# A change to a kernel

A Trainium2 kernel in raw Bass. Each change is traced through the code before it is run; then its result is given, and at the end why.

## The inputs

From the reference program:

~~~python
kernel_name = 'mk_vit_tower_cls_d1_tok_img1024_r4_30b0de'
~~~

The reference program's inputs, by name, type and shape:

~~~text
x: float32 [64, 3, 96, 96]
cls_tok: float32 [1, 1, 256]
L0_tok_W_lin: float32 [256, 768]
L0_tok_b_lin: float32 [256]
L0_tok_class_token: float32 [1, 1, 256]
L0_tok_position_embeddings: float32 [1, 37, 256]
L0_attn_W_up: float32 [256, 1024]
L0_attn_conv_w: float32 [4, 512]
L0_attn_conv_b: float32 [512]
L0_attn_Wq: float32 [128, 4, 4]
L0_attn_Wk: float32 [128, 4, 4]
L0_attn_Wv: float32 [128, 4, 4]
L0_attn_W_ig: float32 [1536, 4]
L0_attn_b_ig: float32 [4]
L0_attn_W_fg: float32 [1536, 4]
L0_attn_b_fg: float32 [4]
L0_attn_norm_w: float32 [512]
L0_attn_skip: float32 [512]
L0_attn_W_down: float32 [512, 256]
L0_ffn_gate_w: float32 [256, 32]
L0_ffn_shared_gate_w: float32 [256, 512]
L0_ffn_shared_up_w: float32 [256, 512]
L0_ffn_shared_down_w: float32 [512, 256]
L0_ffn_routed_gate_w: float32 [32, 256, 512]
L0_ffn_routed_up_w: float32 [32, 256, 512]
L0_ffn_routed_down_w: float32 [32, 512, 256]
~~~

## The kernel

This version passes the check below. Parts that the changes do not touch are left out, as marked.

~~~python
from contextlib import ExitStack
from collections import namedtuple
import numpy as np
import concourse.bass as bass
from concourse import mybir
B, C, HW, P = 64, 3, 96, 16
HP = HW // P
N = HP * HP
S = N + 2
F = C * P * P
D = 256
INNER, NH, PH, PD = 512, 4, 128, 4
TAPS = 4
I = 512
E = 32
T = B * S
GS = 8
G = B // GS
GT = GS * S
TS = 3
R = TS * S
NT = -(-GS // TS)
TILES = G * NT
SHORT = GT - (NT - 1) * R
KF, KD, KI = F // 128, D // 128, INNER // 128
SLOT = 128
EXTRA = (T - 1) // (SLOT + 1)
DW = D + 4
WCOLS = 2 * KD * I + KI * D
# ... lines 30 to 36 left out
def height(j):
    return SHORT if j == NT - 1 else R
def columns(j):
    return slice(j * R, j * R + height(j))
PAIRS = [(slice(0, 2), R), (slice(2, NT), SHORT)]
def groups_phase(nc, block, patches, w_lin, pos, cols, w_up, conv, chan, wq, wk, wv, wvt, w_gates, b_gates,
# ... lines 43 to 45 left out
    fb, ab, mb = banks[0:2], banks[2:6], banks[6:8]
    with ExitStack() as ctx:
        def sb(name, shape, dt=f32):
            return ctx.enter_context(nc.sbuf_tensor(name, shape, dt))
        def sem(name):
            return ctx.enter_context(nc.semaphore(name))
# ... lines 52 to 58 left out
        xn = sb("xn", [R, NT, D])
        xn_hi = sb("xn_hi", [128, KD, GT], f32r)
        xn_lo = sb("xn_lo", [128, KD, GT], f32r)
# ... lines 62 to 64 left out
        h_rows = sb("h_rows", [R, 2, NT, D])
# ... lines 66 to 76 left out
        sd_w = sb("sd_w", [128, KI, D])
# ... lines 78 to 98 left out
        g_mix = sb("g_mix", [R, NT, 2 * NH])
        gl = sb("gl", [R, NT, 2 * NH])
        fabs = sb("fabs", [R, NT, NH])
        fexp = sb("fexp", [R, NT, NH])
        fln = sb("fln", [R, NT, NH])
        logf = sb("logf", [R, NT, NH])
        fsum = sb("fsum", [R, NT, NH])
        a_gate = sb("a_gate", [R, AT])
        top_gate = sb("top_gate", [AT, R])
        top_parts = sb("top_parts", [AT, R], f32r)
        cw = sb("cw", [R, NT, NH, R])
        m_d = sb("m_d", [R, NT, NH])
        exp_md = sb("exp_md", [R, NT, NH])
        norm = sb("norm", [R, NT, NH])
        norm2 = sb("norm2", [R, NT, NH])
        o = sb("o", [R, NT, NH, 128])
        stats_h = sb("stats_h", [R, NT, NH, 6])
        mv_h = sb("mv_h", [R, NT, NH, 2])
        var_h = sb("var_h", [R, NT, NH])
        rstd_h = sb("rstd_h", [R, NT, NH])
        square_h = sb("square_h", [R, NT, NH])
        hst = sb("hst", [128, KI, GT])
        att_t = sb("att_t", [128, KD, GT])
        h2 = sb("h2", [R, 2, NT, D])
        stats2 = sb("stats2", [R, NT, 6])
        mv2 = sb("mv2", [R, NT, 2])
        rstd2 = sb("rstd2", [R, NT])
        xn2 = sb("xn2", [R, NT, D])
        xn2_hi = sb("xn2_hi", [128, KD, GT], f32r)
        xn2_lo = sb("xn2_lo", [128, KD, GT], f32r)
        logits = sb("logits", [R, NT, E])
        top = sb("top", [R, NT, 8])
        top_i = sb("top_i", [R, NT, 8], u32)
        top_f = sb("top_f", [R, NT])
        tanh_s = sb("tanh_s", [R, NT])
        score = sb("score", [R, NT])
# ... lines 135 to 141 stand in the diff
        late = sb("late", [R, NT])
        spot_f = sb("spot_f", [R, NT])
        chosen = sb("chosen", [R, E])
        blank = act_t[:, 0, 0:DW]
        unlisted = act_t[:, 1, 0:EXTRA].bitcast(mybir.dt.int32)
        def within(buffer, pattern, at, shape):
            flat = buffer[:].rearrange(pattern)
            names = "abc"[:len(shape)]
            sizes = {c: n for c, n in zip(names[:-1], shape[:-1])}
            size = int(np.prod(shape))
            return flat[:, at:at + size].rearrange(f"p ({' '.join(names)}) -> p {' '.join(names)}", **sizes)
        up_raw = within(xm, "p a k s t -> p (a k s t)", 0, [KD, 2 * INNER])
        route_raw = within(silu_g, "p k n -> p (k n)", 0, [KD, E])
        q_raw = within(q_t, "p h j t -> p (h j t)", 0, [KI, 128])
        k_raw = within(q_t, "p h j t -> p (h j t)", KI * 128, [KI, 128])
        v_raw = within(att_t, "p k n -> p (k n)", 0, [KI, 128])
        g_raw = within(att_t, "p k n -> p (k n)", KI * 128, [3, KI, 2 * NH])
        up_t = x_act[:, 1].rearrange("p k n -> p (k n)")[:, 0:KI * D].rearrange("p (k d) -> p k d", k=KI)
        pick_raw = o[0:AT].rearrange("p j h d -> p (j h d)")[:, 0:NT * NH * R].rearrange("p (g t) -> p g t", t=R)
        s_w_emb = sem("s_w_emb")
        s_w_front = sem("s_w_front")
        s_w_att = sem("s_w_att")
        s_w_ffn = sem("s_w_ffn")
        s_const = sem("s_const")
        s_prep_mm = sem("s_prep_mm")
        s_prep = sem("s_prep")
        s_patch = sem("s_patch")
        s_emb_mm = sem("s_emb_mm")
        s_ht = sem("s_ht")
        s_h_mm = sem("s_h_mm")
        s_hrows = sem("s_hrows")
        s_st1 = sem("s_st1")
        s_mv1 = sem("s_mv1")
        s_ve1 = sem("s_ve1")
        s_rstd1 = sem("s_rstd1")
        s_xn = sem("s_xn")
# ... lines 178 to 220 left out
        s_sq = sem("s_sq")
        s_last = sem("s_last")
        s_hn = sem("s_hn")
        s_hn_act = sem("s_hn_act")
        s_skip = sem("s_skip")
        s_hnt_mm = sem("s_hnt_mm")
        s_hmix = sem("s_hmix")
        s_hst = sem("s_hst")
        s_wd_mm = sem("s_wd_mm")
        s_att = sem("s_att")
        s_at_mm = sem("s_at_mm")
        s_h2 = sem("s_h2")
        s_st2 = sem("s_st2")
        s_mv2 = sem("s_mv2")
        s_ve2 = sem("s_ve2")
        s_rstd2 = sem("s_rstd2")
        s_xn2 = sem("s_xn2")
        s_xn2t_mm = sem("s_xn2t_mm")
        s_xn2t = sem("s_xn2t")
        s_xn2l = sem("s_xn2l")
        s_rt_mm = sem("s_rt_mm")
        s_lgt = sem("s_lgt")
        s_top = sem("s_top")
        s_topi = sem("s_topi")
        s_hot = sem("s_hot")
        s_ts = sem("s_ts")
        s_score = sem("s_score")
        s_xs = sem("s_xs")
        s_xs_out = sort.s_xs_out
        s_rank_mm = sem("s_rank_mm")
        s_own = sem("s_own")
        s_spot = sem("s_spot")
        s_past = sem("s_past")
        s_id = sort.s_id
        s_blank = sem("s_blank")
        s_zone = sem("s_zone")
# ... lines 257 to 264 stand in the diff
        sort.borrow(cw, o)
        CONV = KI * (TAPS - 1)
        CONSTS = 12 + 2 * TS
        def wait(eng, semaphore, value):
            if value > 0:
                eng.wait_ge(semaphore, value)
        def pipeline(eng, step):
            def group(g):
                return Group(g, g % 2) if 0 <= g < G else None
            for n in range(G):
                step(group(n), group(n - 1), group(n - 2), group(n - 3))
        near, next_last, last = (Group(n, n % 2) for n in range(G - 3, G))
        def rank_bank(m):
            return {G - 2: fb[0], G - 1: ab[0]}.get(m.n, mb[1])
        def xn2_banks(m):
            return fb if m.n >= G - 2 else mb
        def by_act(n):
            return (NT - 1) * NH * n
        def by_dve(n):
            return n
        @block.sync
        def _(sp):
            sp.dma_start(lin_w[:], w_lin).then_inc(s_w_emb, 16)
            def load_patches(f):
                wait(sp, s_emb_mm, KD * f.n)
                src = patches[f.n:f.n + 1].rearrange("g p (k n) -> p (g k) n", k=KF)
                sp.dma_start(patch[:], src).then_inc(s_patch, 16)
            load_patches(Group(0, 0))
            for dst, src in [(pos_t, pos), (col_t, cols)]:
                sp.dma_start(dst[:], src).then_inc(s_w_emb, 16)
            for dst, src in [(up_raw, w_up), (conv_t[:], conv), (chan_t[:], chan)]:
                sp.dma_start(dst, src).then_inc(s_w_front, 16)
            def clear_zones():
                sp.wait_ge(s_blank, 4)
                for zone, row in [(dram.x_zone, D), (dram.b_zone, DW)]:
                    sp.dma_start(zone.rearrange("(e p) d -> p e d", p=SLOT),
                                 blank[:, 0:row].unsqueeze(1).broadcast_to([SLOT, E, row])).then_inc(s_zone, 16)
                sp.dma_start(dram.listed.rearrange("(p k) o -> p (k o)", p=SLOT), unlisted).then_inc(s_zone, 16)
            def xs_out(m):
                sp.wait_ge(s_xs, NT * m.n + NT)
                for b, (tiles, rows) in enumerate(PAIRS):
                    at = m.n * GT + 2 * b * R
                    dst = dram.xs[at:at + rows * (tiles.stop - tiles.start), :]
                    sp.dma_start(dst.rearrange("(j p) d -> p j d", p=rows), xs_rows[0:rows, tiles, :]).then_inc(s_xs_out, 16)
            def base_out(m):
                sp.wait_ge(s_base, 2 * m.n + 2)
                for b, (tiles, rows) in enumerate(PAIRS):
                    at = m.n * GT + 2 * b * R
                    dst = dram.base[at:at + rows * (tiles.stop - tiles.start), :]
                    sp.dma_start(dst.rearrange("(j p) d -> p j d", p=rows), base_rows[0:rows, tiles, 0:D]).then_inc(s_base_out, 16)
# ... lines 315 to 323 left out
            xs_out(near)
            base_out(near)
# ... lines 326 to 337 left out
        def _(pool):
# ... lines 339 to 372 left out
            pool.memset(base_rows[:, :, D:], 0.0).then_inc(s_blank, 1)
            pool.wait_ge(s_blank, 3)
            pool.memset(blank[:, D:D + 1].bitcast(mybir.dt.int32), NOWHERE).then_inc(s_blank, 1)
# ... lines 376 to 386 left out
            def rstd_h_of(a, j):
                pool.wait_ge(s_varh, NT * a.n + j + 1)
                n = height(j)
# ... lines 390 to 398 left out
            def number(m):
                wait(pool, s_base_out, 32 * m.n)
                wait(pool, sort.s_b_put, 16 * NT * m.n)
                pool.tensor_copy(base_rows[:, :, D:D + 1].bitcast(mybir.dt.int32),
# ... lines 403 to 415 left out
            step(None, last, next_last, near)
# ... lines 417 to 422 left out
        def _(act):
# ... lines 424 to 428 left out
            for dst, src in [(down_w[:], w_down), (route_raw, w_route), (sgu_raw[:, 0], w_sgu[:, 0]), (sgu_raw[:, 1], w_sgu[:, 1]),
                             (sd_w[:], w_sd)]:
                act.dma_start(dst, src).then_inc(s_w_ffn, 16)
            def copy(dst, src):
                return act.activation(dst, src, ACT.Copy)
            def split_up():
                act.wait_ge(s_w_front, 3 * 16)
                for z in range(2):
                    half = slice(z * INNER, (z + 1) * INNER)
                    copy(up_hi[:, :, half], up_raw[:, :, half]).then_inc(s_split, 1)
            def split_shared():
                act.wait_ge(s_w_ffn, 5 * 16)
                for c in range(KD):
                    copy(sgu_hi[:, c, :], sgu_raw[:, c]).then_inc(s_split, 1)
                copy(route_w[:, :, 0:E], route_raw).then_inc(s_split, 1)
            def h_rows_of(f):
                for b, (tiles, rows) in enumerate(PAIRS):
                    act.wait_ge(s_h_mm, 2 * f.n + b + 1)
                    dst = h_rows[0:rows, f.p, tiles, :].rearrange("p j d -> p (j d)")
                    copy(dst, fb[b][0:rows, 0:dst.shape[-1]]).then_inc(s_hrows, 1)
            def xn_t_of(f):
                for c in range(KD):
                    act.wait_ge(s_xnt_mm, KD * f.n + c + 1)
                    copy(xn_hi[:, c, :], fb[c][:, 0:GT]).then_inc(s_xnt, 1)
            def xm_of(f, k):
# ... lines 454 to 456 left out
                act.activation(y[:, k].rearrange("p s t -> p (s t)"), fb[k % 2][:, 0:GT], ACT.Identity,
                               bias=conv_t[:, k, TAPS:TAPS + 1], scale=conv_t[:, k, TAPS - 1:TAPS])
                copy(xm[:, f.p, k].rearrange("p s t -> p (s t)"), fb[k % 2][:, 0:GT]).then_inc(s_xm, 1)
            def silu_z_of(f, k):
# ... lines 461 to 464 left out
                act.activation(silu_z[:, f.p, k, :], fb[k % 2][:, 0:GT], ACT.Silu).then_inc(s_sz, 1)
            def mixed_gates(f, bank):
# ... lines 467 to 469 left out
                copy(g_parts[:, 0:short], bank[0:R, GT:GT + short])
                copy(g_parts[0:SHORT, short:], bank[0:SHORT, GT + short:GT + 4 * NH * NT]).then_inc(s_gp, 1)
# ... lines 472 to 477 left out
            def q_of(a):
                for h in range(NH):
# ... lines 480 to 483 left out
                    act.activation(q_t[:, h, NT - 1, 2 * NH:2 * NH + SHORT], ab[h][:, full:GT], ACT.Copy,
                                   scale=float(INNER // NH) ** -0.5).then_inc(s_q, 1)
            def c_t_of(a, j):
                act.wait_ge(s_c_mm, NT * a.n + j + 1)
                n, w = height(j), height(j) + 2 * NH
                copy(c_t[0:n, j, :, 0:w],
# ... lines 490 to 498 left out
            def v_of(a, j):
                act.wait_ge(s_v_mm, NT * a.n + j + 1)
                n = height(j)
                copy(v[0:n, j, :].rearrange("p (h d) -> p h d", h=NH)[:, :, 0:LAST],
# ... lines 503 to 509 left out
            def decay(a, j):
                n = height(j)
                act.wait_ge(s_b_mm, NT * a.n + j + 1)
                for h in range(NH):
                    g = NH * j + h
                    act.activation(cw[0:n, j, h, 0:n], ab[j][0:n, h * n:(h + 1) * n], ACT.Exp,
                                   bias=a_gate[0:n, g:g + 1]).then_inc(s_dmat, 1)
            def exp_m_d(a):
                act.wait_ge(s_md, a.n + 1)
                act.activation(exp_md[:], m_d[:], ACT.Exp).then_inc(s_expmd, 1)
            def head_norm(a, j):
                n = height(j)
                act.wait_ge(s_rstdh, NT * a.n + j + 1)
                for h in range(NH):
                    act.activation(o[0:n, j, h, 0:LAST], ab[j][0:n, h * 128:h * 128 + LAST], ACT.Copy,
                                   scale=rstd_h[0:n, j, h:h + 1]).then_inc(s_hn_act, 1)
            def att_t_of(a, halves=range(KD)):
                for c in halves:
                    act.wait_ge(s_wd_mm, KD * a.n + c + 1)
                    copy(att_t[:, c, :], ab[c][:, 0:GT]).then_inc(s_att, 1)
            def xn2_t_of(m):
                for c in range(KD):
                    act.wait_ge(s_xn2t_mm, KD * m.n + c + 1)
                    copy(xn2_hi[:, c, :], xn2_banks(m)[c][:, 0:GT]).then_inc(s_xn2t, 1)
            def tanh_score(m):
                act.wait_ge(s_top, NT * m.n + NT)
                act.activation(tanh_s[:], top[:, :, 0], ACT.Tanh, scale=0.5).then_inc(s_ts, 1)
            def score_rows(m):
                act.wait_ge(s_score, m.n + 1)
                wait(act, s_xs_out, 32 * m.n)
                wait(act, sort.s_x_put, 16 * NT * m.n)
                for j in range(NT):
                    n = height(j)
                    act.activation(xs_rows[0:n, j, :], xn2[0:n, j, :], ACT.Copy,
                                   scale=score[0:n, j:j + 1]).then_inc(s_xs, 1)
            def silu_g_of(m, k):
# ... lines 546 to 555 stand in the diff
                if f: h_rows_of(f)
                if a:
                    c_t_of(a, 0)
                    c_t_of(a, 1)
                    c_t_of(a, 2)
                    if a.n == 0: mixed_gates(a, mb[0])
                    v_of(a, 0)
                    exp_f(a)
                if f: xn_t_of(f)
                if a:
                    log_f(a)
                    v_of(a, 1)
                    v_of(a, 2)
                if m: xn2_t_of(m)
                if f:
                    xm_of(f, 0)
                    xm_of(f, 1)
                    xm_of(f, 2)
                if a and a.n > 0: skip_of(a)
                if f: xm_of(f, 3)
                if a:
                    decay(a, 0)
                    decay(a, 1)
                    decay(a, 2)
                    exp_m_d(a)
                    if a.n == 0: skip_of(a)
                if m:
                    tanh_score(m)
                    silu_g_of(m, 0)
                    silu_g_of(m, 1)
                if f: silu_z_of(f, 0)
                if f and f.n != 1: x_act_of(f, 0)
                if m: silu_g_of(m, 2)
                if f: silu_z_of(f, 1)
                if m: silu_g_of(m, 3)
                if f and f.n != 1: x_act_of(f, 1)
                if m: score_rows(m)
                if a: head_norm(a, 0)
                if f: silu_z_of(f, 2)
                if a: head_norm(a, 1)
                if f: silu_z_of(f, 3)
# ... lines 597 to 603 stand in the diff
            f, a, m = last, next_last, near
            q_of(a)
            h_rows_of(f)
            c_t_of(a, 0)
            c_t_of(a, 1)
            c_t_of(a, 2)
            v_of(a, 0)
            exp_f(a)
            log_f(a)
            v_of(a, 1)
            xn_t_of(f)
            v_of(a, 2)
            xn2_t_of(m)
            decay(a, 0)
            decay(a, 1)
            xm_of(f, 0)
            decay(a, 2)
            xm_of(f, 1)
            exp_m_d(a)
            tanh_score(m)
            silu_g_of(m, 0)
            skip_of(a)
            xm_of(f, 2)
            head_norm(a, 0)
            xm_of(f, 3)
            silu_g_of(m, 1)
            head_norm(a, 1)
            silu_z_of(f, 0)
            silu_z_of(f, 1)
            silu_z_of(f, 2)
            silu_z_of(f, 3)
            silu_g_of(m, 2)
            score_rows(m)
            att_t_of(a)
# ... lines 638 to 644 stand in the diff
            c_t_of(a, 1)
            c_t_of(a, 2)
            v_of(a, 0)
            exp_f(a)
            log_f(a)
# ... lines 650 to 656 stand in the diff
            exp_m_d(a)
            tanh_score(m)
            skip_of(a)
            silu_g_of(m, 0)
            head_norm(a, 0)
            silu_g_of(m, 1)
            head_norm(a, 1)
# ... lines 664 to 672 stand in the diff
                split(0, 0)
                tanh_score(m)
                silu_g_of(m, 0)
                score_rows(m)
                silu_g_of(m, 1)
                split(0, 1)
                silu_g_of(m, 2)
# ... lines 680 to 686 stand in the diff
            dve.wait_ge(s_w_emb, 3 * 16)
            for c in range(KD):
                dve.tensor_scalar(posb[:, c, :], pos_t[:, c, 1:], col_t[:, c, 0:1], None,
                                  ALU.add).then_inc(s_prep, 1)
                dve.tensor_copy(h_t[:, c, :, 0], col_t[:, c, 2:3].broadcast_to([128, GS])).then_inc(s_prep, 1)
                dve.tensor_scalar(h_t[:, c, :, 1], pos_t[:, c, 0:1].broadcast_to([128, GS]),
                                  col_t[:, c, 1:2], None, ALU.add).then_inc(s_prep, 1)
            dve.wait_ge(s_prep, 6)
            def split_up(z):
                half = slice(z * INNER, (z + 1) * INNER)
                dve.wait_ge(s_split, z + 1)
                dve.tensor_tensor(up_lo[:, :, half], up_raw[:, :, half], up_hi[:, :, half].bitcast(f32),
                                  ALU.subtract).then_inc(s_prep, 1)
            def split_shared():
                for c in range(KD):
                    dve.wait_ge(s_split, 2 + c + 1)
                    dve.tensor_tensor(sgu_lo[:, c, :], sgu_raw[:, c], sgu_hi[:, c, :].bitcast(f32),
                                      ALU.subtract).then_inc(s_prep, 1)
                dve.wait_ge(s_split, 5)
                dve.tensor_tensor(route_w[:, :, E:], route_raw, route_w[:, :, 0:E].bitcast(f32),
                                  ALU.subtract).then_inc(s_prep, 1)
            def merge_weights():
                dve.wait_ge(s_prep_mm, 1)
                dve.tensor_copy(score_w[:].rearrange("p h d -> p (h d)"), ab[0][:, :]).then_inc(s_prep, 1)
                dve.wait_ge(s_prep_mm, 2)
                dve.tensor_copy(gx_w[:].rearrange("p h g -> p (h g)"), ab[1][:, 0:32]).then_inc(s_prep, 1)
                dve.tensor_copy(gm_w[:].rearrange("p h g -> p (h g)"), ab[1][:, 32:64]).then_inc(s_prep, 1)
                dve.wait_ge(s_prep, 11)
                dve.tensor_copy(q_t[:, :, :, 0:2 * NH], gx_w[:].unsqueeze(2).broadcast_to([128, NH, NT, 2 * NH])
                                ).then_inc(s_prep, 1)
                dve.tensor_copy(ident_r[:], ident[:]).then_inc(s_prep, 1)
            def turn_up():
                for b in range(2):
                    dve.wait_ge(s_prep_mm, 3 + b)
                    dve.tensor_copy(up_t[:, 2 * b:2 * b + 2, :].rearrange("p k d -> p (k d)"),
                                    mb[b][:, :]).then_inc(s_prep, 1)
            def mixed_gate_weights():
                dve.wait_ge(s_prep_mm, 5)
                made = mb[1][:, 0:KD * 2 * NH].rearrange("p (c g) -> p c g", c=KD)
# ... lines 726 to 748 left out
            def ln1_stats(f):
                for j in range(NT):
                    if j % 2 == 0:
                        dve.wait_ge(s_hrows, 2 * f.n + j // 2 + 1)
                    n = height(j)
                    dve.bn_stats(stats1[0:n, j, :], h_rows[0:n, f.p, j, :]).then_inc(s_st1, 1)
                for j in range(NT):
                    dve.wait_ge(s_st1, NT * f.n + j + 1)
                    n = height(j)
                    dve.bn_aggr(mv1[0:n, j, :], stats1[0:n, j, :]).then_inc(s_mv1, 1)
            def xn_of(f):
                dve.wait_ge(s_rstd1, f.n + 1)
                for j in range(NT):
                    n = height(j)
                    dve.tensor_scalar(xn[0:n, j, :], h_rows[0:n, f.p, j, :], mv1[0:n, j, 0:1], rstd1[0:n, j:j + 1],
                                      ALU.subtract, ALU.mult).then_inc(s_xn, 1)
            def xn_lo_of(f):
                for c in range(KD):
                    dve.wait_ge(s_xnt, KD * f.n + c + 1)
                    dve.tensor_tensor(xn_lo[:, c, :], fb[c][:, 0:GT], xn_hi[:, c, :].bitcast(f32),
# ... lines 769 to 818 left out
            def weigh(a, j):
                dve.wait_ge(s_dmat, NH * (NT * a.n + j + 1))
                n = height(j)
# ... lines 822 to 829 left out
            def norm_2(a, b):
                tiles, rows = PAIRS[b]
# ... lines 832 to 834 left out
                for j in range(NT)[tiles]:
                    dve.wait_ge(s_pv_mm, NT * a.n + j + 1)
                    dve.tensor_copy(norm[0:rows, j, :], ab[j][0:rows, LAST:512:128]).then_inc(s_nc, 1)
                dve.wait_ge(s_nc, NT * a.n + tiles.stop)
                these, squared = norm[0:rows, tiles], norm2[0:rows, tiles]
                dve.scalar_tensor_tensor(these, these, -1.0, these, ALU.mult, ALU.max).then_inc(s_norm, 1)
                dve.wait_ge(s_norm, done + 1)
                dve.tensor_tensor(these, these, exp_md[0:rows, tiles], ALU.max).then_inc(s_norm, 1)
# ... lines 843 to 847 left out
            def head_stats(a, j):
                n = height(j)
# ... lines 850 to 855 left out
            def head_var(a, j):
                n = height(j)
# ... lines 858 to 865 left out
            def last_channel(a, j):
                n = height(j)
# ... lines 868 to 870 left out
            def head_norm(a, j):
                n = height(j)
# ... lines 873 to 877 left out
            def state(a):
                dve.wait_ge(s_skip, NH * a.n + NH)
                for h in range(NH):
                    if h == 0:
                        dve.wait_ge(s_hnt_mm, a.n + 1)
                    dve.scalar_tensor_tensor(hst[:, h, :], ab[h][:, 0:GT], chan_t[:, h, 0:1], hst[:, h, :],
# ... lines 884 to 887 left out
            def att_t_of(a, c):
                dve.wait_ge(s_wd_mm, KD * a.n + c + 1)
                dve.tensor_copy(att_t[:, c, :], ab[c][:, 0:GT]).then_inc(s_att, 1)
            def h2_of(a):
                for b, (tiles, rows) in enumerate(PAIRS):
                    dve.wait_ge(s_at_mm, 2 * a.n + b + 1)
                    made = ab[2 + b][0:rows, 0:(tiles.stop - tiles.start) * D].rearrange("p (j d) -> p j d", d=D)
                    dve.tensor_tensor(h2[0:rows, a.p, tiles, :], made, h_rows[0:rows, a.p, tiles, :],
                                      ALU.add).then_inc(s_h2, 1)
            def ln2_stats(m):
                for j in range(NT):
                    if j % 2 == 0:
                        dve.wait_ge(s_h2, 2 * m.n + j // 2 + 1)
                    n = height(j)
                    dve.bn_stats(stats2[0:n, j, :], h2[0:n, m.p, j, :]).then_inc(s_st2, 1)
                for j in range(NT):
                    dve.wait_ge(s_st2, NT * m.n + j + 1)
                    n = height(j)
                    dve.bn_aggr(mv2[0:n, j, :], stats2[0:n, j, :]).then_inc(s_mv2, 1)
            def xn2_of(m):
                dve.wait_ge(s_rstd2, m.n + 1)
                for j in range(NT):
                    n = height(j)
                    dve.tensor_scalar(xn2[0:n, j, :], h2[0:n, m.p, j, :], mv2[0:n, j, 0:1], rstd2[0:n, j:j + 1],
                                      ALU.subtract, ALU.mult).then_inc(s_xn2, 1)
            def xn2_lo_of(m):
                for c in range(KD):
                    dve.wait_ge(s_xn2t, KD * m.n + c + 1)
                    dve.tensor_tensor(xn2_lo[:, c, :], xn2_banks(m)[c][:, 0:GT], xn2_hi[:, c, :].bitcast(f32),
                                      ALU.subtract).then_inc(s_xn2l, 1)
            def route(m):
                dve.wait_ge(s_rt_mm, m.n + 1)
                for tiles, rows in PAIRS:
                    made = xn2_banks(m)[0][0:rows, 2 * E * tiles.start:2 * E * tiles.stop]
                    dve.tensor_reduce(logits[0:rows, tiles], made.rearrange("p (j u e) -> p j e u", u=2, e=E), AX.X,
                                      ALU.add).then_inc(s_lgt, 1)
            def choose(m):
                dve.wait_ge(s_lgt, 2 * m.n + 2)
                for j in range(NT):
                    n = height(j)
                    dve.max(top[0:n, j, :], logits[0:n, j, :]).then_inc(s_top, 1)
                for j in range(NT):
                    dve.wait_ge(s_top, NT * m.n + j + 1)
                    n = height(j)
# ... lines 932 to 935 left out
                for j in range(NT):
                    n = height(j)
# ... lines 938 to 942 left out
            def rank_of(m):
                seq = sort.in_order(dve)
                tiles = slice(NT * m.n, NT * m.n + NT)
                dve.wait_ge(s_rank_mm, m.n + 1)
                dve.tensor_tensor(own[:], rank_bank(m)[0:R, 0:NT * E].rearrange("p (j e) -> p j e", e=E),
                                  hot[:, tiles, :], ALU.mult).then_inc(s_own, 1)
                dve.wait_ge(s_own, m.n + 1)
                seq(dve.tensor_reduce(rank[:, tiles], own[:], AX.X, ALU.add))
                seq(dve.tensor_scalar(late[:], rank[:, tiles], SLOT - 0.5, float(NOWHERE), ALU.is_gt, ALU.mult))
                seq(dve.scalar_tensor_tensor(spot_f[:], top_f[:], float(SLOT), rank[:, tiles], ALU.mult, ALU.add))
                dve.tensor_tensor(sort.spot[:, tiles], spot_f[:], late[:], ALU.add).then_inc(s_spot, 1)
            def past_of(m):
                seq = sort.in_order(dve)
                tiles = slice(NT * m.n, NT * m.n + NT)
                seq(dve.tensor_reduce(chosen[:], hot[:, tiles, :].rearrange("p j e -> p e j"), AX.X, ALU.add))
                dve.tensor_tensor(sort.past[:], sort.past[:], chosen[:], ALU.add).then_inc(s_past, 1)
            def expert_act(m, k):
                if m.n == 0 and k == 0:
                    dve.wait_ge(s_zone, 3 * 16)
                dve.wait_ge(s_sg, KI * m.n + k + 1)
                dve.wait_ge(s_gu_mm, 2 * KI * m.n + 2 * k + 2)
                dve.tensor_tensor(act_t[:, k, :], silu_g[:, k % 2, :], mb[1][:, 0:GT], ALU.mult).then_inc(s_act, 1)
            def base_of(m):
                wait(dve, s_base_out, 32 * m.n)
                wait(dve, sort.s_b_put, 16 * NT * m.n)
                for b, (tiles, rows) in enumerate(PAIRS):
                    dve.wait_ge(s_ft_mm, 2 * m.n + b + 1)
                    made = mb[b][0:rows, 0:(tiles.stop - tiles.start) * D].rearrange("p (j d) -> p j d", d=D)
                    dve.tensor_tensor(base_rows[0:rows, tiles, 0:D], made, h2[0:rows, m.p, tiles, :],
# ... lines 972 to 1040 left out
            f, a, m = last, next_last, near
# ... lines 1042 to 1092 left out
            base_of(near)
# ... lines 1094 to 1145 left out
        def _(pe):
# ... lines 1147 to 1160 left out
            def turn_up():
                pe.wait_ge(s_prep, 13)
                for k in range(KI):
                    for c in range(KD):
                        at = (k % 2) * D + c * 128
                        for up_w in (up_hi, up_lo):
                            last = pe.matmul(mb[k // 2][:, at:at + 128], up_w[:, c, k * 128:(k + 1) * 128],
# ... lines 1168 to 1170 left out
            def mixed_gate_weights():
                pe.wait_ge(s_prep, 20)
                for c in range(KD):
                    for k in range(KI):
                        last = pe.matmul(mb[1][:, 8 * c:8 * c + 8], up_t[:, k, c * 128:(c + 1) * 128], gm_w[:, k],
# ... lines 1176 to 1189 left out
            def to_rows(dst, src, done):
                for b, (tiles, rows) in enumerate(PAIRS):
                    for j in range(NT)[tiles]:
                        for c in range(KD):
                            last = pe.transpose(dst[b][0:rows, (j % 2) * D + c * 128:(j % 2) * D + (c + 1) * 128],
                                                src[:, c, columns(j)], ident[:])
                    last.then_inc(done, 1)
            def h_rows_of(f):
# ... lines 1198 to 1200 left out
                to_rows(fb, h_t[:].rearrange("p c s t -> p c (s t)"), s_h_mm)
            def to_columns(dst, src, ready, n, done):
                for c in range(KD):
                    for j in range(NT):
                        if c == 0:
                            pe.wait_ge(ready, NT * n + j + 1)
                        rows = height(j)
                        last = pe.transpose(dst[c][:, columns(j)], src[0:rows, j, c * 128:(c + 1) * 128],
# ... lines 1209 to 1218 left out
            def up(f, k):
# ... lines 1220 to 1227 left out
                split_product(fb[k % 2][:, 0:GT], (up_hi, up_lo), (xn_hi, xn_lo), k * 128).then_inc(s_up_mm, 1)
            def q_of(a, heads_at):
# ... lines 1230 to 1232 left out
                for h in heads_at:
# ... lines 1234 to 1237 left out
                    pe.matmul(ab[h][:, 0:GT], score_w[:, h], x_act[:, a.p, h, :],
                              start=True, stop=True).then_inc(s_q_mm, 1)
            def xm_tile(a, h, j):
                return xm[:, a.p, h, TS * j:TS * j + height(j) // S, :].rearrange("p s t -> p (s t)")
            def v_of(a, j):
# ... lines 1243 to 1245 left out
                for h in range(NH):
                    last = pe.matmul(ab[j][0:height(j), h * 128:(h + 1) * 128], xm_tile(a, h, j), v_w[:, h],
                                     start=True, stop=True)
                last.then_inc(s_v_mm, 1)
            def mixed_gates(f):
                if f.n == 0:
                    bank = mb[0]
# ... lines 1253 to 1256 left out
                for j in range(NT):
                    tile = columns(j)
                    dst = bank[0:height(j), GT + 16 * j:GT + 16 * (j + 1)]
# ... lines 1260 to 1265 left out
            def scores(a, j):
                n, w = height(j), height(j) + 2 * NH
                if j == 0:
                    pe.wait_ge(s_q, NH * a.n + NH)
                for h in range(NH):
                    last = pe.matmul(ab[j][0:n, h * w:(h + 1) * w], x_act[:, a.p, h, columns(j)],
# ... lines 1272 to 1284 left out
            def decay(a, j):
                if j == 0:
                    pe.wait_ge(s_parts, 2 * a.n + 2)
                n = height(j)
# ... lines 1289 to 1295 left out
            def heads(a, j):
                n = height(j)
# ... lines 1298 to 1302 left out
            def heads_t(a):
# ... lines 1304 to 1306 left out
                for j in range(NT):
                    for h in range(NH):
                        n = height(j)
                        last = pe.transpose(ab[h][:, columns(j)], o[0:n, j, h, :], ident[0:n, 0:n])
                last.then_inc(s_hnt_mm, 1)
            def down(a):
                if a.n == 0:
                    pe.wait_ge(s_w_ffn, 5 * 16)
                for k in range(KI):
# ... lines 1316 to 1318 left out
                    for c in range(KD):
                        last = pe.matmul(ab[c][:, 0:GT], down_w[:, k, c * 128:(c + 1) * 128], hst[:, k, :],
# ... lines 1321 to 1323 left out
            def att_rows(a):
                pe.wait_ge(s_att, KD * a.n + KD)
                to_rows(ab[2:4], att_t, s_at_mm)
            def route(m):
                pe.wait_ge(s_xn2l, KD * m.n + KD)
                if m.n == 0:
                    pe.wait_ge(s_prep, 25)
                for j in range(NT):
                    tile, n = columns(j), height(j)
                    for c in range(KD):
                        pe.matmul(xn2_banks(m)[0][0:n, 2 * j * E:2 * (j + 1) * E], xn2_hi[:, c, tile], route_w[:, c],
                                  start=(c == 0), stop=False)
                    for c in range(KD):
                        last = pe.matmul(xn2_banks(m)[0][0:n, 2 * j * E:(2 * j + 1) * E], xn2_lo[:, c, tile],
                                         route_w[:, c, 0:E], start=False, stop=(c == KD - 1))
                last.then_inc(s_rt_mm, 1)
            def ranks(m):
                pe.wait_ge(s_hot, NT * m.n + NT)
                pe.wait_ge(sort.s_const2, 7)
                wait(pe, s_past, m.n)
                if m.n < G - 2:
                    pe.wait_ge(s_act, KI * m.n + 2)
                dst = rank_bank(m)[0:R, 0:NT * E]
                tile0 = NT * m.n
                pe.matmul(dst, sort.before[:], hot[:, tile0:tile0 + NT, :], start=True, stop=False)
                pe.matmul(dst, sort.ones_bf[:], sort.past[:].unsqueeze(1).broadcast_to([R, NT, E]),
                          start=False, stop=False)
                for d in range(1, NT):
                    last = pe.matmul(dst[:, d * E:], sort.ones_bf[:], hot[:, tile0:tile0 + NT - d, :],
                                     start=False, stop=(d == NT - 1))
                last.then_inc(s_rank_mm, 1)
            def gate_up(m, k):
                if k == 0:
                    pe.wait_ge(s_lgt, 2 * m.n + 2)
                    if m.n == 0:
                        pe.wait_ge(s_prep, 24)
                else:
                    pe.wait_ge(s_sg, KI * m.n + k)
                for u in range(2):
                    if u and k:
                        pe.wait_ge(s_act, KI * m.n + k)
                    if u and k == 2 and m.n < G - 2:
# ... lines 1366 to 1381 stand in the diff
                if a:
                    scores(a, 0)
                    scores(a, 1)
                    scores(a, 2)
                    if a.n == 0: mixed_gates(a)
                    v_of(a, 0)
                    v_of(a, 1)
                if f and f.n == 0: stream(ab[3], lin_w, 4)
                if f: to_columns(fb, xn, s_xn, f.n, s_xnt_mm)
                if f and f.n == 0: stream(ab[3], lin_w, 1)
                if a: v_of(a, 2)
                if m: to_columns(mb, xn2, s_xn2, m.n, s_xn2t_mm)
                if f: up(f, 0)
                if a: f_sums(a)
                if f:
                    up(f, 1)
                    up(f, 2)
                if a: gates_t(a)
                if f: up(f, 3)
                if f and f.n == 0: merge_weights()
                if m: route(m)
                if a:
                    tops_t(a)
                    decay(a, 0)
                    decay(a, 1)
                    decay(a, 2)
                if f: up(f, 4)
                if m: gate_up(m, 0)
                if a:
                    heads(a, 0)
                    heads(a, 1)
                if a and a.n == 0:
                    heads(a, 2)
                if f: up(f, 5)
                if a and a.n > 0:
                    heads(a, 2)
                if m: gate_up(m, 1)
                if f:
                    if f.n > 0: mixed_gates(f)
                    up(f, 6)
                if m:
                    ranks(m)
# ... lines 1424 to 1432 stand in the diff
                    turn_up()
                    stream(ab[3], lin_w, 1)
                    mixed_gate_weights()
                if a: down(a)
                if f: q_of(f, range(0, 1))
                if a: att_rows(a)
            pipeline(pe, step)
            f, a, m = last, next_last, near
            q_of(a, range(1, NH))
            h_rows_of(f)
            scores(a, 0)
            scores(a, 1)
            scores(a, 2)
            v_of(a, 0)
            v_of(a, 1)
            to_columns(fb, xn, s_xn, f.n, s_xnt_mm)
            v_of(a, 2)
            to_columns(mb, xn2, s_xn2, m.n, s_xn2t_mm)
            f_sums(a)
            gates_t(a)
            up(f, 0)
            tops_t(a)
            decay(a, 0)
            decay(a, 1)
            decay(a, 2)
            route(m)
            up(f, 1)
            heads(a, 0)
            heads(a, 1)
            gate_up(m, 0)
            heads(a, 2)
            up(f, 2)
            up(f, 3)
            gate_up(m, 1)
            up(f, 4)
            up(f, 5)
            mixed_gates(f)
            up(f, 6)
            ranks(m)
            heads_t(a)
            up(f, 7)
            gate_up(m, 2)
# ... lines 1475 to 1494 stand in the diff
            route(m)
            decay(a, 2)
            stream(fb[1], sd_w, 1)
            heads(a, 0)
            heads(a, 1)
            gate_up(m, 0)
            heads(a, 2)
            gate_up(m, 1)
            ranks(m)
# ... lines 1504 to 1514 stand in the diff
            stream(ab[1], sd_w, 1)
            route(m)
            gate_up(m, 0)
            ranks(m)
            gate_up(m, 1)
            pe.wait_ge(s_past, G)
# ... lines 1521 to 1529 stand in the diff
        self.dram, self.banks = dram, banks
        self.steps = 0
        def sb(name, shape, dt=f32):
            return ctx.enter_context(nc.sbuf_tensor(name, shape, dt))
        def sem(name):
            return ctx.enter_context(nc.semaphore(name))
        self.ident = sb("ident", [128, 128])
        self.x_act = sb("x_act", [128, 2, KI, GT])
        self.silu_z = sb("silu_z", [128, 2, KI, GT])
        self.down_w = sb("down_w", [128, KI, D])
        self.lin_w = sb("lin_w", [128, KF, D])
        assert KD * I <= KI * GT and KF >= KI
        self.wts = [b[:].rearrange("p a k t -> p (a k t)")[:, 0:2 * KD * I] for b in (self.x_act, self.silu_z)]
        self.wts_down = [w[:, 0:KI, :].rearrange("p k d -> p (k d)") for w in (self.down_w, self.lin_w)]
        self.s_wts = [sem(f"s_wts{i}") for i in range(4)]
        self.s_wts_down = [sem(f"s_wts_down{i}") for i in range(4)]
        self.hot = sb("hot", [R, TILES, E], bf16)
        self.base_rows = sb("base_rows", [R, NT, DW])
        self.rank = sb("rank", [R, TILES])
        self.spot = sb("spot", [R, TILES], u32)
        self.past = sb("past", [R, E], bf16)
        self.token = sb("token", [R, TILES], i32)
        self.before = sb("before", [R, R], bf16)
        self.ones_bf = sb("ones_bf", [R, R], bf16)
        self.ones_e = sb("ones_e", [R, E])
        self.levels = sb("levels", [R, EXTRA])
        self.iota_p = sb("iota_p", [R, 1])
        self.n_slots = sb("n_slots", [R, E])
        self.end_slot = sb("end_slot", [R, E])
        self.start_row = sb("start_row", [R, E])
        self.ended = sb("ended", [R, E])
        self.slot_e = sb("slot_e", [R, 1])
        self.table = sb("table", [1, EXTRA + 1], i32)
        self.late_f = sb("late_f", [R, TILES])
        self.early = sb("early", [R, TILES])
        self.late_spot = sb("late_spot", [R, TILES], u32)
# ... lines 1566 to 1605 left out
    def scatter(self, pool, zone, rows, j, t, done):
        n = height(j)
# ... lines 1608 to 1614 left out
    def constants(self, pool):
# ... lines 1616 to 1623 left out
        for dst, pattern, base, cm in [(self.levels, [[SLOT, EXTRA]], SLOT, 0), (self.iota_p, [[1, 1]], 0, 1),
                                       (self.token, [[GT, G], [R, NT]], 0, 1)]:
# ... lines 1626 to 1662 left out
def experts_phase(nc, block, w_exp, out, dram, sort, banks):
# ... lines 1664 to 1667 left out
    with ExitStack() as ctx:
        def sb(name, shape, dt=f32):
            return ctx.enter_context(nc.sbuf_tensor(name, shape, dt))
        def sem(name):
            return ctx.enter_context(nc.semaphore(name))
        wts23 = sb("wts23", [128, 2, 2 * KD * I])
        wts_down23 = sb("wts_down23", [128, 2, KI * D])
        wts = sort.wts + [wts23[:, i, :] for i in range(2)]
        wts_down = sort.wts_down + [wts_down23[:, i, :] for i in range(2)]
        xg = sb("xg", [128, 4, D])
# ... lines 1678 to 1685 left out
        rows = sb("rows", [128, 4, D])
# ... lines 1687 to 1793 left out
        def _(pool):
            def list_late(t):
                n = height(t % NT)
# ... lines 1797 to 1812 left out
            def gather_late_base(k):
# ... lines 1814 to 1817 left out
                gather(dram.base, bg[:, k % 4, 0:D], k - E, s_base_late[k % 4])
# ... lines 1819 to 1829 left out
            for k in range(E):
# ... lines 1831 to 1849 left out
                scatter(k, bg[:, k % 4, D:D + 1].bitcast(u32))
# ... lines 1851 to 1856 left out
        def _(dve):
            def rows_of(k):
# ... lines 1859 to 1861 left out
                dve.scalar_tensor_tensor(rows[:, k % 4, :], banks[6 + k % 2][:, 0:D], 1.0, bg[:, k % 4, 0:D],
# ... lines 1863 to 1867 left out
            def x_lo_of(k):
                e = k % 2
                dve.wait_ge(s_xgt, k + 1)
                dve.tensor_tensor(x_lo[:, e, :], banks[0][:, e * D:(e + 1) * D], x_hi[:, e, :].bitcast(f32),
# ... lines 1872 to 1902 left out
        def _(act):
            def x_of(k):
                e = k % 2
                act.wait_ge(s_xgt_mm, k + 1)
                act.activation(x_hi[:, e, :], banks[0][:, e * D:(e + 1) * D], ACT.Copy).then_inc(s_xgt, 1)
# ... lines 1908 to 1940 left out
        def _(pe):
            def x_of(k):
                fetched(pe, k, s_x_in, s_x_late)
                wait(pe, s_x_lo, k - 1)
                for c in range(KD):
                    last = pe.transpose(banks[0][:, (k % 2) * D + c * 128:(k % 2) * D + (c + 1) * 128],
# ... lines 1947 to 1964 left out
            def down(k):
# ... lines 1966 to 1970 left out
                for c in range(KI):
                    last = pe.matmul(banks[6 + k % 2][:, 0:D], act_et[:, k % 2, c, :],
                                     wts_down[k % 4][:, c * D:(c + 1) * D], start=(c == 0), stop=(c == KI - 1))
# ... lines 1974 to 1993 left out
def vit_tower(nc, patches, w_lin, pos, cols, w_up, conv, chan, wq, wk, wv, wvt, w_gates, b_gates,
              w_down, w_route, w_sgu, w_sd, w_exp, out):
    f32, i32 = mybir.dt.float32, mybir.dt.int32
    dram = Dram(nc.dram_tensor("xs_rows_dram", (T, D), f32).ap(),
                nc.dram_tensor("base_rows_dram", (T, D), f32).ap(),
                nc.dram_tensor("x_zone_dram", (E * SLOT, D), f32).ap(),
                nc.dram_tensor("b_zone_dram", (E * SLOT, DW), f32).ap(),
                nc.dram_tensor("listed_dram", (EXTRA * SLOT, 1), i32).ap())
    with ExitStack() as ctx:
        banks = [ctx.enter_context(nc.psum_tensor(f"bank{i}", [128, 512], f32)) for i in range(8)]
# ... lines 2004 to 2016 left out
def kernel(**inputs):
# ... lines 2018 to 2024 left out
    laid = {
# ... lines 2026 to 2042 left out
        "w_exp": np.concatenate(
            [a[L + "ffn_routed_gate_w"].reshape(E, KD, 128, I).transpose(0, 2, 1, 3).reshape(E, 128, KD * I),
             a[L + "ffn_routed_up_w"].reshape(E, KD, 128, I).transpose(0, 2, 1, 3).reshape(E, 128, KD * I),
             a[L + "ffn_routed_down_w"].reshape(E, KI, 128, D).transpose(0, 2, 1, 3).reshape(E, 128, KI * D)], 2),
# ... lines 2047 to 2051 left out
    out = nc.dram_tensor("out", (T, D), mybir.dt.float32, kind="ExternalOutput").ap()
    vit_tower(nc, *args, out)
    r = run_bass_kernel_spmd(nc, [laid], core_ids=[0])
    return r.results[0]["out"].reshape(B, S, D)
~~~

## The check

Each version is built for the chip and then run in the instruction-level simulator with its race detector on. The run must end, and the outputs must be finite and agree with the reference within bounds. A version can fail by a data race, a semaphore race, a deadlock, NaN or inf, wrong values, a read of memory that it has not written, or a refusal by the build. The simulator fills memory that was never written with NaN and refuses most reads of bytes that still belong to an earlier tile.

## Change 1, to the kernel above

~~~diff
--- before.py
+++ after.py
@@ -135,7 +135,6 @@
         xs_rows = sb("xs_rows", [R, NT, D])
         silu_g = sb("silu_g", [128, 2, GT])
         act_t = sb("act_t", [128, KI, GT])
-        ffn_t = sb("ffn_t", [128, KD, GT])
         base_rows = sort.base_rows
         hot, rank = sort.hot, sort.rank
         own = logits
@@ -257,8 +256,6 @@
         s_gu_mm = sem("s_gu_mm")
         s_sg = sem("s_sg")
         s_act = sem("s_act")
-        s_sd_mm = sem("s_sd_mm")
-        s_ffn = sem("s_ffn")
         s_ft_mm = sem("s_ft_mm")
         s_base = sort.s_base
         s_base_out = sort.s_base_out
@@ -546,10 +543,6 @@
                 act.wait_ge(s_gu_mm, 2 * KI * m.n + 2 * k + 1)
                 wait(act, s_act, KI * m.n + k - 1)
                 act.activation(silu_g[:, k % 2, :], mb[0][:, 0:GT], ACT.Silu).then_inc(s_sg, 1)
-            def ffn_t_of(m, halves=range(KD)):
-                for c in halves:
-                    act.wait_ge(s_sd_mm, KD * m.n + c + 1)
-                    copy(ffn_t[:, c, :], mb[c][:, 0:GT]).then_inc(s_ffn, 1)
             def step(e, f, a, m):
                 if a: q_of(a)
                 if f and f.n == 0: split_up()
@@ -597,7 +590,6 @@
                 if f and f.n == 1:
                     x_act_of(f, 0)
                     x_act_of(f, 1)
-                if m: ffn_t_of(m)
                 if a: att_t_of(a)
                 if f and f.n == 1: split_shared()
             pipeline(act, step)
@@ -638,7 +630,6 @@
             silu_g_of(m, 3)
             x_act_of(f, 0)
             x_act_of(f, 1)
-            ffn_t_of(m, (0,))
             a, m = last, next_last
             q_of(a)
             c_t_of(a, 0)
@@ -650,7 +641,6 @@
             v_of(a, 1)
             xn2_t_of(m)
             v_of(a, 2)
-            ffn_t_of(near, (1,))
             decay(a, 0)
             decay(a, 1)
             decay(a, 2)
@@ -664,9 +654,7 @@
             silu_g_of(m, 2)
             silu_g_of(m, 3)
             score_rows(m)
-            ffn_t_of(m, (0,))
             att_t_of(a, (0,))
-            ffn_t_of(m, (1,))
             def last_group(split):
                 m = last
                 xn2_t_of(m)
@@ -680,7 +668,6 @@
                 split(1, 0)
                 silu_g_of(m, 3)
                 split(1, 1)
-                ffn_t_of(m)
             sort.last_act = last_group
         @block.vector
         def _(dve):
@@ -1366,16 +1353,15 @@
                         pe.wait_ge(s_own, m.n + 1)
                     at = u * I + k * 128
                     split_product(mb[u][:, 0:GT], (sgu_hi, sgu_lo), (xn2_hi, xn2_lo), at).then_inc(s_gu_mm, 1)
-            def shared_down(m, halves=range(KD)):
-                pe.wait_ge(s_act, KI * m.n + KI)
-                for c in halves:
+            def ffn_rows(m, tiles=range(NT)):
+                pe.wait_ge(s_sg, KI * m.n + KI)
+                for j in tiles:
                     for k in range(KI):
-                        last = pe.matmul(mb[c][:, 0:GT], sd_w[:, k, c * 128:(c + 1) * 128], act_t[:, k, :],
-                                         start=(k == 0), stop=(k == KI - 1))
-                    last.then_inc(s_sd_mm, 1)
-            def ffn_rows(m):
-                pe.wait_ge(s_ffn, KD * m.n + KD)
-                to_rows(mb, ffn_t, s_ft_mm)
+                        pe.wait_ge(s_act, KI * m.n + (k + 1 if j == 0 and k < KI - 1 else KI))
+                        last = pe.matmul(mb[j // 2][0:height(j), (j % 2) * D:(j % 2 + 1) * D], act_t[:, k, columns(j)],
+                                         sd_w[:, k, :], start=(k == 0), stop=(k == KI - 1))
+                    if j > 0:
+                        last.then_inc(s_ft_mm, 1)
             def step(e, f, a, m):
                 if a: q_of(a, range(1, NH))
                 if f: h_rows_of(f)
@@ -1424,9 +1410,8 @@
                     gate_up(m, 2)
                 if m: gate_up(m, 3)
                 if f: up(f, 7)
-                if m: shared_down(m)
+                if m: ffn_rows(m)
                 if e: embed(e, 0)
-                if m: ffn_rows(m)
                 if a: heads_t(a)
                 if e: embed(e, 1)
                 if f and f.n == 0:
@@ -1475,20 +1460,19 @@
             down(a)
             gate_up(m, 3)
             att_rows(a)
-            shared_down(m, (0,))
+            ffn_rows(m, (0, 1))
             a, m = last, next_last
             q_of(a, range(NH))
             scores(a, 0)
             scores(a, 1)
             scores(a, 2)
             v_of(a, 0)
-            shared_down(near, (1,))
+            ffn_rows(near, (2,))
             v_of(a, 1)
             to_columns(fb, xn2, s_xn2, m.n, s_xn2t_mm)
             v_of(a, 2)
             f_sums(a)
             gates_t(a)
-            ffn_rows(near)
             tops_t(a)
             decay(a, 0)
             decay(a, 1)
@@ -1504,11 +1488,10 @@
             gate_up(m, 2)
             gate_up(m, 3)
             heads_t(a)
-            shared_down(m, (0,))
+            ffn_rows(m, (0, 1))
             down(a)
             att_rows(a)
-            shared_down(m, (1,))
-            ffn_rows(m)
+            ffn_rows(m, (2,))
             m = last
             stream(ab[1], sd_w, 1)
             to_columns(fb, xn2, s_xn2, m.n, s_xn2t_mm)
@@ -1521,9 +1504,8 @@
             sort.count(pe)
             gate_up(m, 2)
             gate_up(m, 3)
-            shared_down(m)
+            ffn_rows(m)
             sort.slot_table(pe)
-            ffn_rows(m)
 class Sort:
     def __init__(self, ctx, nc, dram, banks):
         f32, i32, u32, bf16 = (mybir.dt.float32, mybir.dt.int32, mybir.dt.uint32, mybir.dt.bfloat16)
~~~

### Trace

1. Hunks in the diff's order.
- Buffer `ffn_t` goes.
- Semaphores `s_sd_mm` and `s_ffn` go.
- The scalar helper `ffn_t_of` goes. It read `mb[c]` and wrote `ffn_t`.
- Its calls in `step`, in both tail sections and in `last_group` go.
- On PE, `shared_down` and the old `ffn_rows` become one `ffn_rows(m, tiles)`. It has `act_t[:, k, columns(j)]` stationary and `sd_w[:, k, :]` moving, writes `mb[j // 2]`, waits on `s_sg` and `s_act`, and increments `s_ft_mm`.
- In PE `step`, the call takes `shared_down`'s place before `embed(e, 0)`.
- In the first tail section, `(0, 1)` runs after `att_rows(a)`, and `(2,)` for `near` runs after `v_of(a, 0)`.
- In the second, `(0, 1)` follows `heads_t(a)`, and `(2,)` follows `att_rows(a)`.
- In the last, the whole call stands before `sort.slot_table(pe)`.

2. Numbers. N = 36, S = 38, GT = 304, R = 114, NT = 3, SHORT = 304 - 228 = 76, D = 256, KI = 4, KD = 2. Tile columns are 0:114, 114:228 and 228:304.

3. Is each matmul legal and of the right shape? The stationary operand is 128 by 114 (76 for j = 2). The moving operand is 128 by 256, and the output is 114 (76) rows by 256 fp32. For j = 0 the target is `mb[0]` columns 0:256, for j = 1 `mb[0]` columns 256:512, for j = 2 `mb[1]` columns 0:256. Each output is 1 KiB inside one 2 KiB bank. Both operands are fp32 SBUF tensors that the old product also multiplied, with the roles exchanged, so no new dtype mix appears.

4. Is it the same value? The old path made the transpose of the product, `sd_w` against `act_t`, then transposed it into rows. The new one sums over k of `act_t[:, k, tile].T @ sd_w[:, k, :]`, directly rows by D. `base_of` reads `mb[b][0:rows, 0:(tiles.stop - tiles.start) * D]`, viewed as j by d: for b = 0 tiles 0 and 1 at 0:256 and 256:512, for b = 1 tile 2 at 0:256 with 76 rows. That matches step 3 exactly.

5. Do the accumulation groups in `mb[0]` disturb each other? The Trainium skill's PSUM page says a first matmul clears the written bits of the whole bank on its quadrants, but not the data. The loop is j outside, k inside, so j = 0 has all four terms before j = 1 issues `start=(k == 0)`. Tile 0 is never added to afterwards, and its data stays. Splitting tiles as (0, 1) then (2,) keeps each group whole. The values survive.

6. Counts of `s_ft_mm`. Old: one increment per pair, so two per group. New: `if j > 0`, so j = 1 gives 2m+1 and j = 2 gives 2m+2. `base_of` waits for `2 * m.n + b + 1`. For m = 0, b = 0 needs 1 (tiles 0 and 1 done, since matmuls complete in order) and b = 1 needs 2. For m = 7: 15 and 16. The split calls give one increment each. The counts agree.

7. Does the first write to `mb[0]` meet a reader? Scalar's `silu_g_of(m, k)` reads `mb[0]` and increments `s_sg` at completion. `pe.wait_ge(s_sg, KI * m.n + KI)` covers k = 0..3. Vector's `expert_act` reads `mb[1]`, not `mb[0]`, so j = 0 with k = 0 may run beside it: the banks differ. `route` and `xn2_lo_of` read `mb[0]` earlier, and `gate_up(m, 0)` waits for `s_lgt` at `2 * m.n + 2`. Nothing is left reading that bank.

8. Does the write to `mb[1]` for j = 2 meet a reader? The wait there is the else arm, `KI * m.n + KI`, so all four `expert_act` reads are complete. Ranks for groups below G-2 also use `mb[1]`, and `gate_up(m, 2)` waits on `s_own`. While j = 2 is written, `base_of` b = 0 may read `mb[0]`, another bank. Its b = 1 read waits for the j = 2 increment.

9. Is each `act_t[:, k]` written before it is read? For j = 0 the waits are 4m+1, 4m+2, 4m+3, 4m+4 for k = 0..3, and `expert_act(m, k)` increments `s_act` once each, on one engine in k order. For m = 3 these are 13, 14, 15, 16. For j > 0 all four are complete. No other increment of `s_act` is printed.

10. Is `act_t` overwritten while the late tile (2,) still reads it? For `near`, `(2,)` runs on PE before `gate_up(m, 0)` of `next_last`. `expert_act(next_last, 0)` waits for `s_gu_mm` from that later matmul, and PE matmuls finish in issue order. For `next_last`, `(2,)` stands before the last group's `gate_up(m, 0)`. The read is protected.

11. Is `sd_w` loaded? `down(a)` at a.n == 0 waits for `s_w_ffn` at 5 * 16, all five DMAs on that semaphore. Group 0 as a is step 2, as m step 3. PE has passed it.

12. When is `mb` written next? In `step`, the next group's `to_columns(mb, ...)` needs `s_xn2`, and in the tail `gate_up` needs `s_lgt`, both incremented by Vector. Vector's order of `base_of` against `xn2_of` or `route` is in left-out lines, but the diff does not touch it, and the new `ffn_rows` issues no later than the old one, so no write gets nearer to that read from this side.

13. Waits that went away with the blocks. The old `ffn_rows` waited on `s_ffn`, which also told PE that Scalar had passed `silu_z_of(f, 3)` and, in the second tail section, `v_of(a, 2)`. Could `embed(e, 1)`, `heads_t` or `decay` have leaned on that? At step 1 there is no m, yet `embed(e, 1)` follows `up(f, 7)`. At step 2 there is no m, yet `heads_t(a)` and `decay(a, j)` run. The common helpers must therefore be ordered without `s_ffn` there, save for a condition on the group number in lines that are left out. The tail's own order, with `tops_t` after `gates_t`, rests on such lines. No printed line shows a gap.

14. Deadlock? The new call stands where `shared_down` stood and demands `s_act` up to the same count, plus `s_sg`, which `expert_act` already waited on. Scalar loses instructions and no remaining printed wait uses `s_ffn` or `s_sd_mm`. `base_of` is released earlier than before. In the last section, `sort.slot_table(pe)` now follows a call with those same `s_act` demands, so no cycle is added. The banks it uses are in left-out lines.

15. Weighing. The arithmetic, layout, counts and bank order all close. The riskiest access is the early write to `mb[0]`, made while Vector may still be in `expert_act`. It is closed by `pe.wait_ge(s_sg, KI * m.n + KI)` together with the reads of `mb[1]` only. What remains is incidental order lost with `s_ffn` in lines not printed, a possible data race. The forecast is a pass.

Verdict before the run: it passes the check (chance of passing: 85 in 100).

### Result

The version passed the check. It also gave the right result on a Trainium2 chip.

## Why change 1 passed

A near version failed with a data race:

~~~text
PsumBankConflict: PSUM bank conflict (core 0): Activation READ(bank6) and the earlier PE WRITE(bank6) both use PSUM bank 6, partitions 0-31, and nothing orders them: the earlier instruction is PE instruction #513 and engine Activation is only synchronized with PE instructions through #498.
Prior Instruction I-4128 :  PE Matmult wait:S[s_act]>=3 out=[dt.float32@bank6_set:[[512, 114], [1, 256]]] in=[dt.float32@sd_w_set+512:[[1024, 128], [1, 256]], dt.float32@act_t_set+608:[[1216, 128], [1, 114]]] start_tensor_calc=False stop_tensor_calc=False tile_size=(128, 128) tile_position=(0, 0) 
[cut]
~~~

From that version to this one:

~~~diff
--- before.py
+++ after.py
@@ -1355,4 +1355,5 @@
                     split_product(mb[u][:, 0:GT], (sgu_hi, sgu_lo), (xn2_hi, xn2_lo), at).then_inc(s_gu_mm, 1)
             def ffn_rows(m, tiles=range(NT)):
+                pe.wait_ge(s_sg, KI * m.n + KI)
                 for j in tiles:
                     for k in range(KI):
~~~

The easiest place to break is the first write of `ffn_rows` into `mb[0]`. Scalar's `silu_g_of(m, 3)` reads that same bank, `mb[0][:, 0:GT]`, and increments `s_sg`. For j = 0 the `s_act` waits are staggered: 4m+1, 4m+2, 4m+3, 4m+4. An `s_act` of 4m+3 proves Vector only through `expert_act(m, 2)`, which waits for `s_sg` at 4m+3, so only the first three Silus are known to be done. The fourth may still be reading.

`pe.wait_ge(s_sg, KI * m.n + KI)` closes this: all four Silu reads are complete before any ffn matmul. Vector's last product then reads only `mb[1]`, so tile 0's terms for k = 0..2 may run beside it.

The near version lacks exactly this line. Its message names a PE write to bank6 with `S[s_act]>=3`, `sd_w_set+512` (2 * 256) and `act_t_set+608` (2 * 304): m = 0, j = 0, k = 2. The Activation READ is likely `silu_g_of(0, 3)`; the message does not print that instruction.

The rule comes from the message: two engines on one PSUM bank and the same partitions need an order. The Trainium skill's PSUM page states the same by bank and quadrant. The deleted `shared_down` waited for `KI * m.n + KI` on `s_act` before its first write, which covered all four Silu reads.

The trace in hindsight. The forecast was right. Step 7 decided it: it names Scalar's reads of `mb[0]` and closes them with the `s_sg` wait, the very line the near version lacks. Step 15 cites the same line, together with the reads of `mb[1]`. Recounted: `s_act` 13 to 16 at m = 3, `s_ft_mm` 15 and 16 at m = 7, one increment each for j = 1 and j = 2.

No step that the verdict rests on proved false. Step 1 has a slip of place: `ffn_rows(near, (2,))` stands after `a, m = last, next_last`, so it belongs to the second tail section, as step 13 counts the sections, and not to the first.

Steps 12, 13 and 14 rested partly on left-out lines: Vector's order, the helpers that might have leaned on `s_ffn`, and the banks of `sort.slot_table`. The passing check settles these doubts for the simulator; the separate chip run gave the right result.

To carry over. When a change lets a matmul start on staggered counts instead of one full count, find every engine still reading the target PSUM bank and check that the first write, not just the last, waits for that reader's final increment or for a count that covers it, as `shared_down`'s full `s_act` count did.
